# A change to a kernel

A Trainium2 kernel in Tile. Each change is traced through the code before it is run; then its result is given, and at the end why.

## The inputs

From the reference program:

~~~python
kernel_name = 'mk_cond_seq_d1_seqx_r2_beb6f3'
def setup_inputs(seed: int=0):
    np.random.seed(seed)
    _w = jnp.asarray
    def _rec_inputs():
        import jax
        import jax.numpy as jnp
        _rk = jax.random.key(seed)
        x = 1.648e-05 + 1 * jax.random.normal(jax.random.fold_in(_rk, 1), (2, 2048, 576), jnp.float32)
        _lenS = 2048 - jax.random.randint(jax.random.fold_in(_rk, 7), (2,), 0, max(1, 2048 // 4) + 1, jnp.int32)
        _lenS2 = 2048 - jax.random.randint(jax.random.fold_in(_rk, 8), (2,), 0, max(1, 2048 // 4) + 1, jnp.int32)
        cond_1152 = 0.00914911 + 1.00357 * jax.random.normal(jax.random.fold_in(_rk, 11), (2, 576), jnp.float32)
        return (x, cond_1152)
    x, cond_1152 = _rec_inputs()
    def _L0_cond_setup():
        import jax, jax.numpy as jnp
        import numpy as np
        HID = 576
        HEADS = 16
        HD = HID // HEADS
        MLP = int(HID * 4.0)
        def _ln(x, eps, gamma=None, beta=None):
            mu = jnp.mean(x, axis=-1, keepdims=True)
            var = jnp.mean(jnp.square(x - mu), axis=-1, keepdims=True)
            y = (x - mu) / jnp.sqrt(var + eps)
            if gamma is not None:
                y = y * gamma + beta
            return y
        key = jax.random.key(seed)
        ks = jax.random.split(key, 12)
        B, N, C = (8, 512, HID)
        s = lambda k, *sh: jax.random.normal(k, sh, dtype=jnp.float32) * 0.02
        return {'x': jax.random.normal(ks[0], (B, N, C), dtype=jnp.float32), 'c': jax.random.normal(ks[1], (B, C), dtype=jnp.float32), 'w_qkv': s(ks[2], C, 3 * C), 'b_qkv': jnp.zeros((3 * C,), jnp.float32), 'w_proj': s(ks[3], C, C), 'b_proj': jnp.zeros((C,), jnp.float32), 'qn_g': jnp.ones((HD,), jnp.float32), 'qn_b': jnp.zeros((HD,), jnp.float32), 'kn_g': jnp.ones((HD,), jnp.float32), 'kn_b': jnp.zeros((HD,), jnp.float32), 'w1': s(ks[4], C, MLP), 'b1': jnp.zeros((MLP,), jnp.float32), 'w2': s(ks[5], MLP, C), 'b2': jnp.zeros((C,), jnp.float32), 'w_ada': s(ks[6], C, 6 * C), 'b_ada': jnp.zeros((6 * C,), jnp.float32)}
    _L0_cond_all = _L0_cond_setup()
    _L0_cond_in = {k: v for k, v in _L0_cond_all.items() if k in ('w_qkv', 'b_qkv', 'w_proj', 'b_proj', 'qn_g', 'qn_b', 'kn_g', 'kn_b', 'w1', 'b1', 'w2', 'b2', 'w_ada', 'b_ada')}
    del _L0_cond_all
    return {'x': x, 'cond_1152': cond_1152, 'L0_cond_w_qkv': _L0_cond_in['w_qkv'], 'L0_cond_b_qkv': _L0_cond_in['b_qkv'], 'L0_cond_w_proj': _L0_cond_in['w_proj'], 'L0_cond_b_proj': _L0_cond_in['b_proj'], 'L0_cond_qn_g': _L0_cond_in['qn_g'], 'L0_cond_qn_b': _L0_cond_in['qn_b'], 'L0_cond_kn_g': _L0_cond_in['kn_g'], 'L0_cond_kn_b': _L0_cond_in['kn_b'], 'L0_cond_w1': _L0_cond_in['w1'], 'L0_cond_b1': _L0_cond_in['b1'], 'L0_cond_w2': _L0_cond_in['w2'], 'L0_cond_b2': _L0_cond_in['b2'], 'L0_cond_w_ada': _L0_cond_in['w_ada'], 'L0_cond_b_ada': _L0_cond_in['b_ada']}
~~~

## The kernel

This version passes the check below. Parts that the changes do not touch are left out, as marked.

~~~python
from contextlib import ExitStack, contextmanager
import concourse.bass as bass
import concourse.tile as tile
from concourse import mybir
from concourse.masks import make_identity
from concourse._compat import with_exitstack
F32 = mybir.dt.float32
F32R = mybir.dt.float32r
I32 = mybir.dt.int32
AF = mybir.ActivationFunctionType
ALU = mybir.AluOpType
AX = mybir.AxisListType
PSUM = bass.MemoryType.PSUM
P = 128
BOUND = 32.0
FULL = 4
NKC = FULL + 1
DIMS = 32
@with_exitstack
def dit_block(
    ctx: ExitStack,
    tc: tile.TileContext,
    x: bass.AP,
    cond_t: bass.AP,
    w_qkv: bass.AP,
    b_qkv: bass.AP,
    w_proj: bass.AP,
    b_proj: bass.AP,
    qn_g: bass.AP,
    qn_b: bass.AP,
    kn_g: bass.AP,
    kn_b: bass.AP,
    w1: bass.AP,
    b1_t: bass.AP,
    w2: bass.AP,
    b2: bass.AP,
    w_ada: bass.AP,
    b_ada: bass.AP,
    b_ada_t: bass.AP,
    out: bass.AP,
):
    nc = tc.nc
    B, N, C = x.shape
    MLP = w1.shape[1]
    HD = qn_g.shape[0]
    H = C // HD
    NT = N // P
    NPAIR = H // 2
    HALF = C // 2
    BLK = 512
    NBLK = N // BLK
    TPB = BLK // P
    NF = MLP // P
    HV = HD + 1
    NQK = 2 * C // P
    SCALE = HD**-0.5
    const = ctx.enter_context(tc.tile_pool(name="const", bufs=1))
    dram = ctx.enter_context(tc.tile_pool(name="dram", bufs=1, space=bass.MemoryType.DRAM))
    psum = {}
    @contextmanager
    def psum_pools():
        with (
            tc.tile_pool(name="ps_s", bufs=3, space=PSUM) as psum["s"],
            tc.tile_pool(name="ps_a", bufs=1, space=PSUM) as psum["a"],
        ):
            yield
    turns = {}
    def s_tile():
        if "next" in turns:
            turns["next"] = (turns["next"] - 1) % 4
# ... lines 71 to 77 stand in the diff
        stack = ExitStack()
        pool = stack.enter_context(tc.tile_pool(name=name, bufs=bufs, side=side, reuse_waits="tile"))
        return pool, stack.close
# ... lines 81 to 89 stand in the diff
                del psum[n]
        return close
    def load_rows(dst, w):
        nc.sync.dma_start(out=dst[:, 0:4, :], in_=w[0:512, :].rearrange("(k p) f -> p k f", p=P))
        for r0 in (0, 64):
            nc.sync.dma_start(out=dst[r0 : r0 + 64, 4, :], in_=w[512:576, :])
    def halves(ap):
        return ap.rearrange("p (a f) -> p a f", a=2)
    ident = const.tile([P, P], F32, name="ident")
    make_identity(nc, ident)
    eps6 = const.tile([P, 1], F32, name="eps6")
    nc.gpsimd.memset(eps6, 1e-6)
    eps5 = const.tile([P, 1], F32, name="eps5")
    nc.gpsimd.memset(eps5, 1e-5)
    small_sb = const.tile([1, 1], I32, name="small_sb")
    vector_in_order = tc.manual_schedule(engines={mybir.EngineType.DVE})
    vector_in_order.__enter__()
    mod = const.tile([P, 4, NKC, B], F32, name="mod")
    gate_dram = dram.tile([4, B, C], F32, name="gate_dram")
    sil = const.tile([P, NKC, 32], F32, name="sil")
    PART = 320
    def gate_rows(pool, which, b):
        g = pool.tile([P, C], F32, name=f"gate_{which}_{b}")
        nc.sync.dma_start(out=g, in_=gate_dram[which, b, :].partition_broadcast(P))
        return g
    def ada_weights(pool, pair):
        was = [pool.tile([P, NKC, C], F32, name="wa") for _ in pair]
        ws_in = [w_ada[:, j * C : (j + 1) * C] for j in pair]
        for wa, w in zip(was, ws_in):
            nc.sync.dma_start(out=wa[0:64, FULL, :], in_=w[512:576, :])
        for k in (0, 2):
            for wa, w in zip(was, ws_in):
                nc.sync.dma_start(
                    out=wa[:, k : k + 2, :],
                    in_=w[0:512, :].rearrange("(p k) f -> p k f", k=FULL)[:, k : k + 2, :],
                )
        return was
    def ada_rows(was):
        ps = bank()[:, :PART]
        for k in range(NKC):
            kk = P if k < FULL else 64
            for c in range(4):
                i, a = divmod(c, 2)
                nc.tensor.matmul(
                    ps[32 * c : 32 * c + 32, :],
                    sil[:kk, k, :],
                    was[i][:kk, k, 256 * a : 256 * a + PART],
                    start=(k == 0),
                    stop=(k == FULL),
                )
        return ps
    def row_parts(pair):
        for c in range(4):
            i, a = divmod(c, 2)
            n = 256 if a == 0 else PART
            yield i, slice(32 * c, 32 * c + B), slice(256 * a, 256 * a + n), slice(0, n)
    def feature_biases(pool, pair, queue):
        bb = pool.tile([P, PART], F32, name="fb", bufs=1)
        nc.gpsimd.memset(bb, 0.0)
        for i, r, f, n in row_parts(pair):
            b_j = b_ada[pair[i] * C : (pair[i] + 1) * C]
            queue.dma_start(out=bb[r, n], in_=b_j[f].partition_broadcast(B))
        return bb
    def feature_rows(pool, was, bb, ps=None):
        nc.vector.tensor_scalar_add(bb[0:64, :], bb[0:64, :], 1.0)
        ps = ada_rows(was) if ps is None else ps
        rows = pool.tile([P, 384], F32, name="rows", bufs=1)
        nc.vector.tensor_tensor(rows[:, :PART], ps, bb, ALU.add)
        nc.vector.tensor_tensor(rows[:, PART:], ps[:, 256:PART], bb[:, 256:PART], ALU.add)
        return rows
    def features(rows, whichs):
        tp = bank()[:, :384].rearrange("p (s r) -> p s r", s=3)
        for s in range(3):
            nc.tensor.transpose(tp[:, s, :], rows[:, s * P : (s + 1) * P], ident)
        for a, chunks in enumerate((slice(0, 2), slice(2, 5))):
            for i in range(2):
                n = chunks.stop - chunks.start
                r0 = 32 * (2 * i + a)
                nc.vector.tensor_copy(mod[:, whichs[i], chunks, :], tp[:, :n, r0 : r0 + B])
    def gate_biases(pool, pair, bias_ins):
# ... lines 170 to 208 left out
    with psum_pools(), tc.tile_pool(name="ada", bufs=2) as ada:
# ... lines 210 to 240 left out
        turned = s_tile()
# ... lines 242 to 278 left out
    def transposed(src, tail, apart=False):
        ps = s_tile()
        t4, t1 = ps[:, 0, :], (s_tile() if apart else ps)[:, 1, :]
# ... lines 282 to 335 left out
    def attention_inputs(b, qk, vt, vv):
        with tc.tile_pool(name=f"a1_{b}", bufs=1) as a1, tc.tile_pool(name=f"a2_{b}", bufs=3) as a2:
# ... lines 338 to 343 left out
            nc.gpsimd.memset(vt[:, NT * H * HV :], 0.0)
# ... lines 345 to 350 left out
            def products(t, xnt):
                for w in range(3):
                    ps = s_tile()
# ... lines 354 to 394 left out
    def attention(b, qk, vt):
        with tc.tile_pool(name=f"b1_{b}", bufs=1) as b1p, tc.tile_pool(name=f"b2_{b}", bufs=2) as b2p:
# ... lines 397 to 404 left out
            def by_feature(n, p, blk, dst, g):
# ... lines 406 to 410 left out
                tp = s_tile()[:, 0, :]
# ... lines 412 to 426 left out
            def largest(p, step):
# ... lines 428 to 431 left out
                ps = s_tile()
# ... lines 433 to 442 left out
            def shifted_q(p, qb):
                st = stage["m", qb % 2]
                nc.vector.tensor_reduce(
                    st[:, :, :, HD], maxima.pop((p, qb)), AX.X, ALU.max, negate=True
# ... lines 447 to 450 left out
            def scores(p, qt, kc):
                ps = s_tile()
# ... lines 453 to 460 left out
            def values(p, acc, pt, kc):
                for h in range(2):
                    v0 = (kc * H + 2 * p + h) * HV
                    nc.tensor.matmul(
                        acc[64 * h : 64 * h + 64, :],
                        vt[:, v0 : v0 + 64],
# ... lines 467 to 470 left out
            def finish(p, qb, acc):
                ot = b2p.tile([P, BLK], F32, name="ot")
                nc.scalar.copy(ot, acc)
                tp = s_tile()[:, 0, :]
# ... lines 475 to 493 left out
            for p in range(NPAIR):
                behind = None
                for s in range(steps):
# ... lines 497 to 506 left out
                    if kc == 0:
                        acc = acc_tile()
                    behind = (acc, pt, kc)
# ... lines 510 to 513 left out
    def projection(b, qk):
        with tc.tile_pool(name=f"c1_{b}", bufs=1) as c1, tc.tile_pool(name=f"c2_{b}", bufs=3) as c2:
# ... lines 516 to 529 left out
            for t in range(NT):
# ... lines 531 to 534 left out
                ps = s_tile()
# ... lines 536 to 546 left out
    def block_of_any():
        gains_by_partition()
        with tc.tile_pool(name="ada_later", bufs=2) as ada:
# ... lines 550 to 552 left out
        with tc.tile_pool(name="qkv", bufs=1) as qkvp:
            for b in range(B):
                qk = qkvp.tile([P, 2, NT, C], F32, name="qk")
                vt = qkvp.tile([P, NT * H * HV + 64 - HV], F32, name="vt")
                vv = vt[:, 0 : NT * H * HV].rearrange("p (t h e) -> p t h e", t=NT, h=H)
                attention_inputs(b, qk, vt, vv)
                attention(b, qk, vt)
                projection(b, qk)
        with tc.tile_pool(name="m1", bufs=1) as m1, tc.tile_pool(name="m2", bufs=2) as m2:
# ... lines 562 to 589 left out
            for n in range(B * NBLK):
                b, blk = divmod(n, NBLK)
                x1, xnt = nxt
                for f2 in range(NF // 2):
                    ps = s_tile()
# ... lines 595 to 605 left out
                for i in range(TPB):
                    ps = s_tile()
# ... lines 608 to 621 left out
    def head_rows(first, count=HD):
        at = first
        while at < first + count:
            n = min(P - at % P, first + count - at)
            yield at // P, at % P, at - first, n
            at += n
    def block_of_small():
        xs = {}
        def token_tiles(count, width=C, squares=1):
            pool, close = opened("xs", side="right")
            more = [pool.tile([P, width], F32, name=f"xt{i}") for i in range(count - 1)]
# ... lines 633 to 644 left out
        vt = kv.tile([P, NT * H * HV + 64 - HV], F32, name="vt")
        vv = vt[:, 0 : NT * H * HV].rearrange("p (t h e) -> p t h e", t=NT, h=H)
# ... lines 647 to 664 left out
        nc.gpsimd.memset(vt[:, NT * H * HV :], 0.0)
# ... lines 666 to 678 left out
        def rows_chosen(work):
            at = {i: work.tile([P, P], F32, name=f"sel{i}") for i in range(2)}
            for sel in at.values():
                nc.gpsimd.memset(sel, 0.0)
            nc.vector.tensor_copy(
                at[0][0:DIMS, :].rearrange("p (i d) -> p i d", d=DIMS),
                ident[0:DIMS, 0:DIMS].unsqueeze(1).to_broadcast([DIMS, 4, DIMS]),
            )
            for i in range(4):
                nc.vector.tensor_copy(
                    at[1][DIMS : 2 * DIMS, 32 * i : 32 * i + 16].rearrange("p (d r) -> p d r", r=4),
                    ident[DIMS : 2 * DIMS, DIMS:HD].unsqueeze(2).to_broadcast([DIMS, 4, 4]),
                )
            return at
        def gains_by_row(at):
            ps = s_tile()[:, 0, 0:8]
            for i, sel in at.items():
# ... lines 696 to 837 left out
        def tile_loaded(src, queue):
            xt = xs["tiles"].pop(0)
            xs["tiles"].append(xt)
# ... lines 841 to 848 left out
        def squares_turned(xt, queue, squares=None):
# ... lines 850 to 852 left out
            xs["count"] = xs.get("count", 0) + 1
            turned = dram.tile([C, P], F32, name=f"turned{xs['count']}")
# ... lines 855 to 887 left out
        def inputs(b, weights, making, work, xnts, turned, loaded):
# ... lines 889 to 910 left out
            def by_feature(t, w0=0, w1=2, ready=True, queue=nc.sync):
# ... lines 912 to 926 left out
                if t in key_blocks and w1 == 2:
                    taken.append(take_k_block(*key_blocks[t]))
            def product(w, t, ps=None, steps=(0, 1)):
                ps = ps or s_tile()
# ... lines 931 to 957 left out
            def begun(t):
                if t + 4 < NT:
                    loaded[t + 4] = tile_loaded(x[b, (t + 4) * P : (t + 5) * P, :], nc.gpsimd)
                if t + 2 < NT and t + 2 not in xnts:
                    xnts[t + 2] = input_loaded(turned.pop(t + 2), nc.gpsimd)
            def turned_ahead(t):
                if t + 3 in loaded:
                    turned[t + 3] = tile_turned(loaded.pop(t + 3), nc.gpsimd)
# ... lines 966 to 984 left out
            def seven_products(w, t0, operands):
# ... lines 986 to 1005 left out
                for group in ((1,), (2, 6), (5, 7), (4, 3)):
                    ps = s_tile()
# ... lines 1008 to 1050 left out
            def features_begun(t):
                if t < NT and t not in xnts:
                    xnts[t] = input_loaded(turned.pop(t), nc.gpsimd, work if t % 4 == 3 else None)
# ... lines 1054 to 1058 left out
            def finishing(w, t0):
# ... lines 1060 to 1075 left out
                def turned_out():
# ... lines 1077 to 1087 left out
                    if w == 1:
                        if t0 % 4 == 2 and t0 < NT - 2:
                            taken.append(take_k_block(t0 - 2, t0 + 2))
                        elif t0 >= NT - 4:
                            taken.append(take_k_block(t0, t0 + 2))
# ... lines 1093 to 1096 left out
            def rows_made():
                slots["now"] += 1
                if taken and slots["due"][0] <= slots["now"]:
                    slots["due"].pop(0)
                    taken.pop(0)()
# ... lines 1102 to 1185 left out
            if b == 0:
                made, ends_made, bias_made, bias_spread, kept, summed = making
                done, modulated = 3, {0, 1, 2}
                rows = {1: tile_normed(loaded.pop(1))}
                ends_made(2)
                rows[2] = tile_normed(loaded.pop(2))
# ... lines 1192 to 1215 left out
            for t in range(NT - 2):
                modulated_ahead(t)
                begun(t)
                if t >= done:
                    q = product(0, t)
                k = product(1, t) if t >= done else two_steps(1, t)
                if t >= done:
                    biased(0, q, t)
                if b == 0 and t == 0:
                    xnts[done] = input_loaded(turned.pop(done), nc.gpsimd)
                    turned_ahead(t + 1)
                turned_ahead(t)
                biased(1, k, t)
                if t > 0:
                    head_scale(t - 1)
                if t >= done:
                    v = product(2, t)
                    biased(2, v, t)
                if b == 0 and t == TPB + 1:
                    kept()
                if b == 0 and t > TPB + 1 and summed:
                    summed.pop(0)()
                if t >= 2:
                    by_feature(t - 2)
                squared(t)
            t0, t1 = NT - 2, NT - 1
            modulated_ahead(t0)
            k0, k1, q0, q1 = (product(w, t) for w in (1, 0) for t in (t0, t1))
            head_scale(t0 - 1)
            by_feature(t0 - 2, ready=False)
            biased(1, k0, t0)
            squared(t0, 1, 2)
            by_feature(t0 - 1, 1, 2, ready=False)
            head_scale(t0, 1, 2)
            biased(1, k1, t1)
            squared(t1, 1, 2)
            by_feature(t0, 1, 2, ready=False)
            head_scale(t1, 1, 2)
            biased(0, q0, t0)
            squared(t0, 0, 1)
            by_feature(t1, 1, 2, ready=False, queue=nc.gpsimd)
            v0 = product(2, t0)
            key_rows = [*taken]
            for do in key_rows[:-2]:
                do()
            head_scale(t0, 0, 1)
            biased(0, q1, t1)
            squared(t1, 0, 1)
            by_feature(t0 - 1, 0, 1, ready=False)
            v1 = product(2, t1)
            head_scale(t1, 0, 1)
            by_feature(t0, 0, 1, ready=False)
            biased(2, v0, t0)
            by_feature(t1, 0, 1, ready=False)
            biased(2, v1, t1)
            taken = key_rows[-2:]
            return taken
        NG = NT // 4
        def attend(b, pool, hooks, key_rows):
            def scores(p, qb, g):
                i, j = p % 2, qb % 2
                pts = []
                for k0 in (2 * g * P, (2 * g + 1) * P):
                    keys = slice(k0, k0 + P)
                    banks = [bank() for _ in range(4)]
                    for k, q, first in (
                        (km[i], qm[j], True),
                        (ke[i].bitcast(F32R), qe[j].bitcast(F32R), False),
                    ):
                        for r0, ps in zip(range(0, P, 32), banks):
                            r = slice(r0, r0 + (DIMS if first else 4 * (HD - DIMS)))
                            nc.tensor.matmul(ps, k[r, keys], q[r, :], start=first, stop=not first)
                    for c in range(2):
                        pt = pool.tile([P, 2, BLK], F32, name="pt", bufs=5)
                        for h in range(2):
                            nc.scalar.activation(pt[:, h, :], banks[2 * c + h], AF.Exp, scale=SCALE)
                        pts.append((pt, k0 // P + c * NT // 2))
                return pts
            def values(p, pts):
                acc = bank()
                for pt, kc in pts:
# ... lines 1297 to 1304 stand in the diff
                        )
                return acc
            def finish(p, qb, ot, den=None):
                if den is None:
                    den = pool.tile([P, BLK], F32, name="den")
                for h in range(2):
                    sums = den_dram[b, p, qb, h, :]
                    nc.sync.dma_start(out=sums.unsqueeze(0), in_=ot[64 * h + HD : 64 * h + HD + 1, :])
                    nc.sync.dma_start(out=den[64 * h : 64 * h + 64, :], in_=sums.partition_broadcast(64))
                def divided(c0=0, c1=BLK):
                    part = slice(c0, c1)
                    nc.vector.reciprocal(den[:, part], den[:, part])
                    nc.vector.tensor_tensor(ot[:, part], ot[:, part], den[:, part], ALU.mult)
                    cols = slice(qb * BLK + c0, qb * BLK + c1)
                    for h in range(2):
                        for c, row, d, n in head_rows((2 * p + h) * HD):
                            for r in (row,) if c < FULL else (row, row + 64):
                                nc.sync.dma_start(
                                    out=held["qo"][r : r + n, c, cols], in_=ot[64 * h + d : 64 * h + d + n, part]
                                )
                return divided
            steps = [(p, qb, g) for p in range(NPAIR) for qb in range(NBLK) for g in range(NG)]
            behind, later = None, [[] for _ in range(13)]
            ended = None
            for p, qb, g in [*steps, (None, None, None)]:
                pts = None if p is None else scores(p, qb, g)
                if (p, qb) == (0, 0) and g < len(key_rows):
                    key_rows[g]()
                if g == 0 and (p, qb) != (NPAIR - 1, NBLK - 1):
                    for i, do in enumerate(take_q(*((p, qb + 1) if qb + 1 < NBLK else (p + 1, 0)))):
                        later[1 + i].append(do)
                if g == 1 and qb == 0 and p + 1 < NPAIR:
                    for i, do in enumerate(take_k(p + 1)):
                        later[3 + NG * i].append(do)
                if behind is not None:
                    bp, bqb, bg, bpts = behind
                    acc = values(bp, bpts)
                    if bg == 0:
                        last = (bp, bqb) == (NPAIR - 1, NBLK - 1)
                        ot = spare[9][:, :BLK] if last else pool.tile([P, BLK], F32, name="ot", bufs=2)
                        nc.vector.tensor_copy(ot, acc)
                    else:
                        nc.vector.tensor_tensor(ot, acc, ot, ALU.add)
                    if p is None:
                        ended = finish(bp, bqb, ot, spare[10][:, :BLK])
                    elif bg == NG - 1:
                        later[2 if bp == NPAIR - 1 else 3].append(finish(bp, bqb, ot))
                if (p, qb, g) in hooks:
                    due = hooks[p, qb, g]() or []
                    later[1] = due[:1] + later[1]
                    later[2] = due[1:] + later[2]
                later.append([])
                for do in later.pop(0):
                    do()
                behind = (p, qb, g, pts)
            for do in [do for group in later for do in group]:
                do()
            return ended
        def paired_weights(b, less=None):
            pool, close = opened("wp", side="right")
            wp = pool.tile([P, FULL, C], F32, name="wp")
            wp4 = pool.tile([P, 1, HALF], F32, name="wp4")
            less_loaded = lambda: nc.sync.dma_start(out=less, in_=w_proj[512:576, HALF:])
            making = [] if less is None else [less_loaded]
            if less is None:
                less = pool.tile([64, HALF], F32, name="wp4_less")
                less_loaded()
            sums = pool.tile([P, 3, 2, HALF], F32, name="wp_sums")
            nc.sync.dma_start(out=wp, in_=w_proj[0:512, :].rearrange("(k p) f -> p k f", p=P))
            last_chunk(wp4, w_proj, 1, HALF)
            gate_pool, close_gate = opened("gate", side="right")
            gate = gate_rows(gate_pool, 0, b)
            left, right = slice(0, HALF), slice(HALF, C)
            tt = nc.vector.tensor_tensor
            scaled = lambda k0: tt(
                wp[:, k0 : k0 + 2], wp[:, k0 : k0 + 2], gate.unsqueeze(1).to_broadcast([P, 2, C]), ALU.mult
            )
            def ends_scaled():
                tt(wp4[0:64, 0], wp4[0:64, 0], gate[0:64, left], ALU.mult)
                tt(wp4[64:128, 0], wp4[64:128, 0], gate[64:128, right], ALU.mult)
# ... lines 1385 to 1408 left out
        def outputs_in_pairs(b, weights, rooms, scratch, behind):
# ... lines 1410 to 1417 left out
            def seven(t0, more):
# ... lines 1419 to 1430 left out
                for group in ((1,), (2, 6), (5, 7), (4, 3)):
                    ps = s_tile()
# ... lines 1433 to 1453 left out
            def summed(t0, pair):
                for t in (t0, t0 + 1):
                    x1 = x1s.pop(t)
                    nc.vector.tensor_tensor(x1, x1, pair[:, t - t0], ALU.add)
                    nc.gpsimd.dma_start(out=x1_dram[b, t * P : (t + 1) * P, :], in_=x1)
                    wanted.append(t + len(scratch))
# ... lines 1460 to 1464 left out
            for j, t0 in enumerate(range(0, NT, 2)):
# ... lines 1466 to 1470 left out
                while wanted:
                    residual(wanted.pop(0))
# ... lines 1473 to 1482 left out
        def rows_ahead(src, count, places):
# ... lines 1484 to 1489 left out
            def measure(t, at=None):
                at = rows(t) if at is None else at
                st = xs["pool"].tile([P, 2, 6], F32, name="st", bufs=2)
                for a in range(2):
                    nc.vector.bn_stats(st[:, a, :], at[:, a * HALF : (a + 1) * HALF])
                nc.vector.bn_aggr(mv[:, t, :], st.rearrange("p a s -> p (a s)"))
            def root():
                value, half, by = (xs["pool"].tile([P, NT], F32, name=n, bufs=1)[:, :count] for n in ("value", "half", "by"))
                near, tt, ts = rstd[:, :count], nc.vector.tensor_tensor, nc.vector.tensor_scalar
                ts(value, mv[:, :count, 1], 1e-6, None, ALU.add)
# ... lines 1500 to 1528 left out
        for b in range(B):
# ... lines 1530 to 1577 left out
            def also(block, g, do):
                at = (*divmod(block, NBLK), g)
                before = hooks.get(at)
                hooks[at] = (lambda: (before(), do())[0]) if before else do
# ... lines 1582 to 1589 left out
            else:
# ... lines 1591 to 1602 left out
                def features_early():
                    opening["xnts"] = {t: input_loaded(opening["turned"].pop(t), nc.gpsimd) for t in range(3)}
# ... lines 1605 to 1613 left out
            if b + 1 < B:
                for i in range(4):
                    psum["s"].tile([P, 2, 512], F32, tag=f"s{i}", name="s")
                turns["next"] = 3
            wp, close_wp = opening["wp"]
            if b + 1 < B:
# ... lines 1620 to 1624 left out
                behind.setdefault(7, []).append(lambda x1: attention_ended(0, BLK // 2))
                behind.setdefault(9, []).append(lambda x1: attention_ended(BLK // 2))
                behind.setdefault(11, []).append(lambda x1: root())
# ... lines 1628 to 1630 left out
                places = [vt[:, i * size // 2 : (i + 1) * size // 2] for i in range(2)]
                rooms = (
                    [at[:, 0 : 2 * C].rearrange("p (a f) -> p a f", a=2) for at in places],
                    [first_sums] + [sums_room(at[:, 2 * C : 2 * C + 6 * P]) for at in places],
                    [at[:, 2 * C + 6 * P :] for at in places],
# ... lines 1636 to 1638 left out
                nc.gpsimd.memset(vv[:, 0 : -(-size // (H * HV)), :, HD], 1.0)
# ... lines 1640 to 1696 left out
        def due(t, do):
            behind.setdefault(t, []).append(lambda x1: do())
# ... lines 1699 to 1711 left out
        rooms = (
            [at[:, :, 0:C] for at in places[0:2]],
            [first_sums] + [sums_room(at[:, 0, :]) for at in places[2:4]],
# ... lines 1715 to 1733 left out
        banks = stack.enter_context(tc.tile_pool(name="ps_m", bufs=1, space=PSUM, reuse_waits="tile"))
# ... lines 1735 to 1812 left out
        def ahead(job):
            n, f = divmod(job, HF)
            def at(**offsets):
# ... lines 1816 to 1820 left out
            for what, todo in at(read=0, turn=-2, load=-5, modulate=2):
# ... lines 1822 to 1827 left out
                elif what == "read":
                    turned_loaded(block, cols, rows_ahead.pop(todo), nc.sync)
# ... lines 1830 to 1833 left out
        def weights_made(c):
# ... lines 1835 to 1847 left out
            def stored(j, count, src):
                j += 7 * c if not tail else 28
                dst = w_kept[:, :, j * QUARTER : (j + count) * QUARTER].rearrange("i p f -> p i f")
                to_store.append(lambda: nc.sync.dma_start(out=dst, in_=src))
# ... lines 1852 to 1930 left out
        ):
            for job in range(0, NB * HF, 2):
                (n0, f0), (n1, f1) = divmod(job, HF), divmod(job + 1, HF)
                hidden_stored(job - 2)
                while to_store:
                    to_store.pop(0)()
# ... lines 1937 to 1951 left out
                for _ in range(2):
                    if job >= 2 and making_weights:
                        making_weights.pop(0)()
# ... lines 1955 to 1977 left out
        sums[0].append(hs.tile([P, FULL, P], F32, name="fourth"))
# ... lines 1979 to 2072 left out
        for i, (n, m) in enumerate(products):
            if i + 1 < len(products):
                sums_made(i + 1, slice(0, 4))
            while to_finish:
                finished(*to_finish.pop(0))
# ... lines 2078 to 2081 left out
            quadrant, xr = quadrants.get(m), rows_of_x.pop(i, None)
# ... lines 2083 to 2112 left out
            if quadrant:
                to_finish.append((z, n, *quadrant, xr, gate))
# ... lines 2115 to 2125 left out
def kernel(**inputs):
# ... lines 2127 to 2143 left out
    for name, a in laid_out.items():
        a = _np.ascontiguousarray(a)
        arrays[f"in_{name}_dram"] = a
        args.append(nc.dram_tensor(f"in_{name}_dram", a.shape, _mybir.dt.from_np(a.dtype), kind="ExternalInput").ap())
    args.append(nc.dram_tensor("out_0_dram", given["x"].shape, _mybir.dt.float32, kind="ExternalOutput").ap())
# ... lines 2149 to 2152 left out
~~~

## The check

Each version is built for the chip and then run in the instruction-level simulator with its race detector on. The run must end, and the outputs must be finite and agree with the reference within bounds. A version can fail by a data race, a semaphore race, a deadlock, NaN or inf, wrong values, a read of memory that it has not written, or a refusal by the build. The simulator fills memory that was never written with NaN and refuses most reads of bytes that still belong to an earlier tile. Tile gives a tile its slot at its first write; tiles of one tag take their slots in the order in which the code first writes them, while other ready work may be reordered; a deadlock over slots is found when the kernel is built. The race detector takes semaphore waits and drains, with what follows from them, as order. Queue order serves between TensorE's matmuls and transposes, except in the row-tile case below; on another engine it does not order a compute instruction's write after an earlier compute instruction's read, whatever the distance. It also counts as data races, when nothing orders them, two engines on one PSUM bank and 32-partition quadrant, reads included; two matmuls from different row tiles of one tiling mode into one bank and quadrant; and two Pool instructions in which different Q7 cores both read or both write the same 16 partitions, the cores being counted from each operand's start partition. A wait on an engine's compute instruction covers its earlier compute instructions. Most reads of SBUF or PSUM bytes last written under another tensor's name are refused, padding included.

## Change 1, to the kernel above

~~~diff
--- before.py
+++ after.py
@@ -71,7 +71,11 @@
             return psum["s"].tile([P, 2, 512], F32, tag=f"s{turns['next']}", name="s")
         return psum["s"].tile([P, 2, 512], F32, tag="s", name="s")
     def bank():
-        return psum["b"].tile([P, 512], F32, tag="b", name="b") if "b" in psum else s_tile()[:, 0, :]
+        if "b" not in psum:
+            return s_tile()[:, 0, :]
+        at = psum["ring"].pop(0)
+        psum["ring"].append(at)
+        return at
     def acc_tile():
         return psum["a"].tile([P, 512], F32, tag="acc", name="acc")
     def opened(name, bufs=1, side="left"):
@@ -81,9 +85,12 @@
     def opened_psum(**bufs):
         stack = ExitStack()
         for n, count in bufs.items():
+            each = 1 if n == "b" else count
             psum[n] = stack.enter_context(
-                tc.tile_pool(name=f"ps_{n}", bufs=count, space=PSUM, reuse_waits="tile")
+                tc.tile_pool(name=f"ps_{n}", bufs=each, space=PSUM, reuse_waits="tile")
             )
+            if n == "b":
+                psum["ring"] = [psum[n].tile([P, 512], F32, tag=f"b{i}", name=f"b{i}") for i in range(count)]
         def close():
             stack.close()
             for n in bufs:
@@ -1297,8 +1304,8 @@
                     for h in range(2):
                         v0 = (kc * H + 2 * p + h) * HV
                         nc.tensor.matmul(
-                            acc[64 * h : 64 * h + 64, :],
-                            vt[:, v0 : v0 + 64],
+                            acc[64 * h : 64 * h + HV, :],
+                            vt[:, v0 : v0 + HV],
                             pt[:, h, :],
                             start=pt is pts[0][0],
                             stop=pt is pts[-1][0],
~~~

### Trace

1. The diff, hunk by hunk.
- Hunk 1, `bank()`: with `"b"` in `psum` it no longer makes a fresh tile of tag `b`; it rotates through `psum["ring"]`. Callers in the printed lines are `scores` (four banks per key half), `values` (`acc`), `ada_rows` and `features`.
- Hunk 2, `opened_psum`: pool `ps_b` gets `bufs=1` and `count` tiles `[P, 512]` F32 with tags `b0`, `b1`, and so on, one bank each.
- Hunk 3, `values`: the matmul output shrinks from 64 to `HV` partitions per head, and the stationary operand from 64 to `HV` columns of `vt`.

2. Constants. C = 576, HD = 36, H = 16, HV = 37, NT = 16, NG = 4, NPAIR = 8, NBLK = 4, BLK = 512, DIMS = 32.

3. PSUM space. Before: one tag with `count` slots of 2 KiB. After: `count` tags with one slot of 2 KiB each. The total is `count` banks in both versions. The call that sets `count` is left out; with 8 banks per partition it is at most 8, and at least 4, since `scores` holds four banks at once in the passing code.

4. Ring order in `attend`, taking count = 8 as the worked case.
- Step 0, `scores`: k0 = 0 takes ring 0 to 3, k0 = 128 takes 4 to 7. `behind` is None, so there is no `acc`.
- Step 1: `scores` takes 0 to 3 and 4 to 7, and `values` takes 0.
- Step 2: `scores` takes 1 to 4, then 5, 6, 7, 0, and `acc` is 1.
- A middle step n: `scores` and `values` make nine calls per step, so by these alone `acc` moves on by one bank each step.
- Last trip, p is None: only `values` is called.

Is a bank handed out again while its value is still wanted? The four `banks` are read by the activations `banks[2 * c + h]` inside the same k0 trip, before the next `bank()` call. `acc` is read by `tensor_copy(ot, acc)` or `tensor_tensor(ot, acc, ot, ALU.add)` directly after `values` returns. With count of 4 or more the four banks of a trip are distinct. In the printed lines every read is traced before the next handout of that tile. The bodies of `take_q`, `take_k`, the hooks and `key_rows` are left out.

5. Order on a reused tile. Step 2's matmul into ring 0 follows VectorE's read of `acc` from step 1. Both now name one tile, so Tile tracks the write after the read and emits the semaphore. The same holds for ScalarE's Exp read followed by the `values` matmul. Two engines do not meet on one bank without a wait.

6. Row tiles into one bank. In `scores`, `zip(range(0, P, 32), banks)` pairs row tile r0 with a bank, and K is 32 then 16. Because the ring shifts by one per step, a bank written from row tile 0 in step 1 (ring 4) is written from row tile 96 in step 2. Tile gives two TensorE instructions only queue order. Between them stands the Exp read, which waits on the earlier `stop` matmul, and the later matmul waits on that read. A wait on the `stop` matmul covers the earlier `start` one. After an `acc` use, the VectorE read makes the same chain. The chain of waits orders the pair.

7. Written-bits. Each `scores` group opens with `start=first`, and its K=32 matmul writes all 128 partitions of its bank. In `values`, h = 0 writes partitions 0 to 36 (quadrants 0 and 1) and h = 1 writes 64 to 100 (quadrants 2 and 3). The Trainium skill, page "PSUM — Partial Sum Buffer", states that a first matmul clears bits over the bank in the quadrants it writes, and that groups in different quadrants are independent. Both heads have `start=pt is pts[0][0]`, so each clears its own two quadrants and overwrites. The sums over the four `pts` are right.

8. Legality of hunk 3. The output starts at partition 0 or 64, with 37 partitions and 512 fp32 columns, one bank. The stationary operand is 128 by 37 in SBUF. The largest v0 is (15·16 + 15)·37 = 9435, ending at 9472 = NT·H·HV, inside `vt`. Output partitions and stationary columns agree at 37.

9. Who wrote `acc` partitions 37 to 63 and 101 to 127? `nc.vector.tensor_copy(ot, acc)` reads all 128 partitions, and `values` no longer writes these. With a fresh tile per call they would belong to an earlier tile and be refused. With the ring, the tile is persistent, named `b0` and so on. The first `acc` is the seventeenth `bank()` call of `attend`; with count at most 8, the sixteen calls before it, all from `scores` in the printed lines, have written every ring tile over all 128 partitions and 512 columns, under that same name. The read therefore finds written bytes of its own tile. If the pool is reopened for b = 1, `psum["ring"]` is rebuilt and steps 0 and 1 fill it again before the first `acc`.

10. What those rows hold. The same page says bytes that the matmul does not write keep their old data. They hold raw scores of an earlier trip, finite numbers. `ot` adds four such sets over g = 0 to 3, still finite. In `finish`, `den` is filled for all 128 partitions from `ot[64 * h + HD]`, row 36 or 100, the ones column at index 36 of the 37, which is still computed. It is a sum of exponentials and positive, so `reciprocal` and the product stay finite. The stores read `ot[64 * h + d : 64 * h + d + n]` with d + n at most 36 from `head_rows`, so the stale rows never reach `held["qo"]`. Before the change these rows also held unwanted finite values.

11. Other callers. `ada_rows` writes `ps[32c : 32c+32, :320]` for c = 0 to 3 with `start=(k == 0)`, covering what `feature_rows` reads. `features` writes 384 columns by three transposes and reads within them. If either runs on a ring tile, its reads are covered by its own writes. `feature_rows` accepts a `ps` made earlier; the lines that pass it are left out.

12. Slots. Each `b{i}` tile has its own single slot, so no other tile of the pool waits on a ring slot's release and no cycle among them forms. The `pt`, `ot` and `den` tags are unchanged.

13. Weighing. No fault follows from the printed lines. The riskiest new access is `tensor_copy(ot, acc)` over partitions that `values` leaves unwritten; it is closed by the earlier `nc.tensor.matmul(ps, k[r, keys], q[r, :], start=first, ...)` into the same persistent tile. The next risk, different row tiles in one bank, is closed by the Exp read between them. What remains is any left-out caller that holds a bank across many handouts. The version is expected to pass.

Verdict before the run: it passes the check (chance of passing: 77 in 100).

### Result

The version passed the check. It also gave the right result on a Trainium2 chip.

## Why change 1 passed

A near version read memory that it had not written, or went out of bounds:

~~~text
RuntimeError: Attempt to read data for psum tensor b_1918 (id: 71) accessed memory that's potentially conflicting with
  - b_1870 (line 74, id: 63)
~~~

From that version to this one:

~~~diff
--- before.py
+++ after.py
@@ -72,5 +72,9 @@
         return psum["s"].tile([P, 2, 512], F32, tag="s", name="s")
     def bank():
-        return psum["b"].tile([P, 512], F32, tag="b", name="b") if "b" in psum else s_tile()[:, 0, :]
+        if "b" not in psum:
+            return s_tile()[:, 0, :]
+        at = psum["ring"].pop(0)
+        psum["ring"].append(at)
+        return at
     def acc_tile():
         return psum["a"].tile([P, 512], F32, tag="acc", name="acc")
@@ -82,7 +86,10 @@
         stack = ExitStack()
         for n, count in bufs.items():
+            each = 1 if n == "b" else count
             psum[n] = stack.enter_context(
-                tc.tile_pool(name=f"ps_{n}", bufs=count, space=PSUM, reuse_waits="tile")
+                tc.tile_pool(name=f"ps_{n}", bufs=each, space=PSUM, reuse_waits="tile")
             )
+            if n == "b":
+                psum["ring"] = [psum[n].tile([P, 512], F32, tag=f"b{i}", name=f"b{i}") for i in range(count)]
         def close():
             stack.close()
~~~

The weak spot is `nc.vector.tensor_copy(ot, acc)`. It reads all 128 partitions, but `values` now writes only `HV` = 37 per head, so partitions 37 to 63 and 101 to 127 are left alone. Before the change, `acc[64 * h : 64 * h + 64, :]` covered them.

The deciding rule comes from the check and the message: most reads of bytes last written under another tile's name are refused. In the near version `bank()` made a fresh tile of tag `b` per call. That version differs from the passing kernel only by the narrowed matmul in `values`, so the refused read of `b_1918` against `b_1870` is of an `acc`, over rows that an earlier tile had left in that slot.

Here `psum["ring"]` holds persistent tiles. Before a tile serves as `acc`, `nc.tensor.matmul(ps, k[r, keys], q[r, :], ...)` in `scores` has written all 128 partitions of it under the same name. The stale rows hold finite scores, and the stores take only rows 0 to 36 of each head, which `values` writes: `d + n` is at most 36 for `held["qo"]`, and row `HD` = 36 goes to `den_dram`.

The message is stricter than the Trainium skill, page "PSUM — Partial Sum Buffer", which states that bytes a matmul skips keep their old data and stay readable. The near version would therefore likely give right values on a chip (not run).

The trace in hindsight. Step 9 decided it: it saw that a fresh tile would be refused and that the persistent tile closes the read, which the near version's message bears out. Steps 3, 4 and 9 rested on the left-out `count`, taken as 8 in step 4 and as at most 8 in steps 3 and 9; steps 4 and 9 rested also on the left-out bodies of `take_q`, `take_k`, the hooks and `key_rows`. Step 11 rested on the left-out caller that passes `ps`. The pass, with the right result on the chip, settles for these inputs the doubt of step 13 about a bank held across many handouts, and the race detector raised nothing on the row tiles of step 6.

To carry over. When a matmul's PSUM output is narrowed to fewer partitions while the evacuating read still covers all 128, check that the skipped partitions were written earlier under the same tile name, are finite, and are never stored. A tile made fresh per call has no such earlier write.
